# A change to a kernel

A Trainium2 kernel in raw Bass. Each change is traced through the code before it is run; then its result is given, and at the end why.

## The inputs

From the reference program:

~~~python
kernel_name = 'mk_gnn_ffn_d2_gnn_r32_44c3b0'
~~~

The reference program's inputs, by name, type and shape:

~~~text
x: float32 [3125, 256]
src: int32 [53125]
dst: int32 [53125]
edge_attr_64: float32 [53125, 64]
L0_gnn_Wq: float32 [256, 256]
L0_gnn_Wk: float32 [256, 256]
L0_gnn_Wv: float32 [256, 256]
L0_gnn_We: float32 [64, 8]
L0_gnn_Wo: float32 [256, 256]
L0_gnn_bo: float32 [256]
L0_ffn_W1: float32 [256, 1024]
L0_ffn_b1: float32 [1024]
L0_ffn_Wg: float32 [1024, 8]
L0_ffn_bg: float32 [8]
L0_ffn_Wd: float32 [8, 1024, 256]
L0_ffn_bd: float32 [8, 256]
L1_gnn_W1: float32 [256, 256]
L1_gnn_W2: float32 [256, 256]
L1_gnn_b: float32 [256]
L1_ffn_Wr: float32 [256, 8]
L1_ffn_br: float32 [8]
L1_ffn_ln_g: float32 [8, 256]
L1_ffn_ln_b: float32 [8, 256]
L1_ffn_W1: float32 [8, 256, 1024]
L1_ffn_b1: float32 [8, 1024]
L1_ffn_W2: float32 [8, 1024, 256]
L1_ffn_b2: float32 [8, 256]
~~~

## The kernel

This version passes the check below. Parts that the changes do not touch are left out, as marked.

~~~python
from contextlib import ExitStack
import concourse.bass as bass
from concourse import mybir
F32 = mybir.dt.float32
BF16 = mybir.dt.bfloat16
I32 = mybir.dt.int32
ALU = mybir.AluOpType
ACT = mybir.ActivationFunctionType
AX = mybir.AxisListType
N_NODES, D = 3125, 256
N_EDGES, ED = 53125, 64
H, DH = 8, 32
X, C = 8, 1024
P = 125
T = N_NODES // P
G = 5
NG = T // G
E = 128
# ... lines 19 to 23 left out
GI = 4
# ... lines 25 to 34 left out
S = 128
# ... lines 36 to 55 left out
def build(nc, x, src, dst, edge_attr_64, L0_gnn_Wq, L0_gnn_Wk, L0_gnn_Wv, L0_gnn_We, L0_gnn_Wo, L0_gnn_bo,
# ... lines 57 to 65 left out
    def sem(name):
        return top.enter_context(nc.semaphore(name))
# ... lines 68 to 71 left out
    with top:
# ... lines 73 to 90 left out
        iota_row = sb(top, "iota_row", [E, P])
        before = sb(top, "before", [E, E])
# ... lines 93 to 122 left out
        dve_order = Order(sem("dve_order"))
# ... lines 124 to 189 left out
        with ExitStack() as st:
# ... lines 191 to 285 left out
            def _(pool):
# ... lines 287 to 302 left out
                nc.gpsimd.iota(iota_row[:], pattern=[[1, P]], base=0, channel_multiplier=0,
# ... lines 304 to 480 left out
            def _(v):
# ... lines 482 to 537 left out
                nc.vector.memset(end_i[96:E, :], 0)
                nc.vector.memset(local_g[:], 0.0)
                nc.vector.memset(base_g[:], 0)
                link(nc.vector.memset(src_t[:], 0))
                v.wait_ge(s_dst, 48)
                nc.vector.tensor_copy(prev_f[:], prev_i[:])
                link(nc.vector.tensor_copy(dst_f[:], dst_i[:]))
                link(nc.vector.tensor_tensor(same[:, 1:J], dst_f[:, 1:J], dst_f[:, 0:J - 1], ALU.is_equal))
                nc.vector.tensor_tensor(begins[:, 0:1], dst_f[:, 0:1], prev_f[:], ALU.not_equal)
                link(nc.vector.tensor_scalar(begins[:, 1:J], same[:, 1:J], -1.0, 1.0, ALU.mult, ALU.add))
                nc.vector.tensor_tensor_scan(rank_e[:], begins[:], begins[:], 0.0, ALU.add, ALU.max).then_inc(s_run, 1)
                deviations(0, 1)
                v.wait_ge(s_runpre, 1)
                link(nc.vector.tensor_copy(run_pre[:], psR[0:E, 0, 0:1]))
                nc.vector.tensor_scalar(rank_e[:], rank_e[:], run_pre[:, 0:1], -1.0, ALU.add, ALU.add).then_inc(s_rank, 1)
                v.wait_ge(s_num, 2)
                link(nc.vector.tensor_scalar(sel[:], node_row, prev_f[:, 0:1], None, ALU.is_ge))
                nc.vector.scalar_tensor_tensor(sel[:], node_row, dst_f[:, J - 1:J], sel[:], ALU.is_lt, ALU.mult)
                link(nc.vector.tensor_scalar(dst_hi[:], dst_i[:], 7, 7, ALU.logical_shift_right, ALU.logical_shift_left))
                link(nc.vector.tensor_copy(dst_h[:], dst_hi[:]))
                link(nc.vector.tensor_tensor(dst_l[:], dst_f[:], dst_h[:], ALU.subtract))
                v.sem_inc(s_sel, 1)
                deviations(1, 3)
                v.wait_ge(s_const, 10)
                ends(range(3 * G))
                deviations(3, NG)
                ends(range(3 * G, T))
                v.wait_ge(s_rowe, T + 2)
                nc.vector.scalar_tensor_tensor(end_f[:], psP[0:P, 2 * T:3 * T], float(J), end_f[:], ALU.mult, ALU.add).then_inc(s_end, 1)
                degrees()
                places()
                v.wait_ge(s_klo, 2)
                second_part(2)
                v.wait_ge(s_src, 32)
                nc.vector.tensor_copy(src_gf[:], src_g[:]).then_inc(s_srcf, 1)
                third_part(2)
                v.wait_ge(s_rankd, 16)
                link(nc.vector.tensor_scalar(base_f[:], by_tile(rank_g)[:, :, 0], -(R - 1) / 2, 1.0 / R, ALU.add, ALU.mult))
                link(nc.vector.tensor_scalar(base_f[:], base_f[:], MAGIC, None, ALU.add))
                link(nc.vector.tensor_scalar(base_f[:], base_f[:], MAGIC, None, ALU.subtract))
                nc.vector.tensor_copy(base_g[:, 0:G], base_f[:]).then_inc(s_local, 1)
                link(nc.vector.tensor_scalar(base_p[:], base_f[:], float(R), None, ALU.mult))
                nc.vector.tensor_tensor(by_tile(local_g)[:, :, 0:ET], by_tile(rank_g), base_p[:].unsqueeze(2).to_broadcast([NK, G, ET]),
                                        ALU.subtract).then_inc(s_local, 1)
                second_part(3)
                third_part(3)
                v.wait_ge(s_srcT, 1)
                nc.vector.tensor_copy(src_t[0:ET, 0:NK], psT[0:ET, 0, 0:J].rearrange("p (u k) -> p k u", u=G)).then_inc(s_srck, 1)
                second_part(4)
                third_part(4)
        score = sb(top, "score", [E, H, J])
        s_eaz = sem1("ea_zeroed")
        s_webd, s_ea = sem1("we_loaded"), [sem1(f"ea{g}_loaded") for g in range(GI)]
        s_loc = [sem1(f"locals{g}_loaded") for g in range(GI)]
        s_kp = [sem1(f"k_parts{n}_loaded") for n in range(5)]
        s_free, s_ead, s_eae, s_es, s_esk = (sem1(n) for n in ("rows_free", "ea_turned", "ea_fetched", "edge_score_done",
                                                       "edge_score_kept"))
        s_oh, s_ohu, s_cnt, s_webz, s_cntz = (sem1(n) for n in ("onehots_made", "onehots_used", "counts_done", "we_zeroed",
                                                       "zero_lhs"))
        s_kt, s_kabs, s_kta, s_kx, s_kfree, s_dT, s_dk, s_dst1 = (sem1(n) for n in (
            "k_onehots", "k_distances", "k_onehots_act", "k_expanded", "k_banks_free", "dots_turned", "dots_kept", "dots_stored"))
        with ExitStack() as st:
            we2 = sb(st, "we2", [2 * ED, 2 * H])
            kp = sb(st, "kp", [3 * R, KB, D], BF16)
            loc = sb(st, "loc", [3 * R, GI, G * E], BF16)
            k_at = sb(st, "k_at", [3 * R, CB])
            k_neg = sb(st, "k_neg", [3 * R, CB])
            part_of = sb(st, "part_of", [3 * R, 2])
            dist = sb(st, "dist", [3 * R, CB - CD, G * E], BF16)
            oh_k = sb(st, "oh_k", [3 * R, 2, CB, G * E], BF16)
            ea = sb(st, "ea", [E, GI, G * ED])
            eaT = sb(st, "eaT", [128, GI, 3 * E])
            dots = sb(st, "dots", [E, H, J])
            lo = sb(st, "lo", [E, J])
            hi = sb(st, "hi", [E, J])
            src_f = sb(st, "src_f", [E, J])
            oh_lo = sb(st, "oh_lo", [E, GI, G, P], BF16)
            oh_hi = sb(st, "oh_hi", [E, GI, G, T], BF16)
            zb = sb(st, "zb", [P, P], BF16)
            psE = ps(st, "psE1", [128, 2, 512])
# ... lines 618 to 623 stand in the diff
            K_GROUPS = (0, 1, 2, 3, 4)
            K_ENDS = [min(KB, g * G * ET // R + CB) for g in K_GROUPS[1:]] + [KB]
            K_SLOT = (0, 1, 0, 1)
            BANKS = ((0, 2), (2, 4), (4, G))
            CH = 112
            CHUNKS = [(a, min(a + CH, J)) for a in range(0, J, CH)]
            turned = sb(st, "dots_turned", [CH, len(CHUNKS) - 1, H, ET])
            turned_last = qr[:].rearrange("p g u d -> p (g u d)")[:, 0:H * ET].rearrange("p (h q) -> p h q", h=H)
            TURNS = tuple((-(-b // G) // GI + 1, c) for c, (a, b) in enumerate(CHUNKS[:-1]))
            HEADS = ((0, 3), (3, 6), (6, H))
            def load_k(eng, n):
                a, b = (K_ENDS[n - 1] if n else 0), K_ENDS[n]
                for c in range(3):
                    eng.dma_start(kp[c * R:(c + 1) * R, a:b, :],
                                  k_rows[a * R:b * R, c * D:(c + 1) * D].rearrange("(b r) d -> r b d", r=R)).then_inc(s_kp[n], 16)
            @block.sync
            def _(sp):
                def load_ea(i, g, tail):
                    at = bass.ds((i * GI * G + g * G) * ED, G * ED)
                    sp.wait_ge(s_ead, i * GI + g + 1)
                    sp.dma_start(ea[0:112, g, :], eav[0:112, at]).then_inc(s_ea[g], 16)
                    sp.dma_start(ea[112:FULL, g, :], eav[112:FULL, at]).then_inc(s_ea[g], 16)
                    if tail:
                        sp.dma_start(ea[FULL:FULL + 1, g, :], ear[:, at]).then_inc(s_ea[g], 16)
                    else:
                        sp.sem_inc(s_ea[g], 16)
                def load_locals(i, g, reused=True):
                    if reused:
                        sp.wait_ge(s_kt, i * GI + g + 2)
                        sp.wait_ge(s_kta, i * GI + g + 2)
                    sp.dma_start(loc[:, (g + 1) % GI, :], locals_[bass.ds((i * GI + g + 1) * G * E, G * E)]
                                 .partition_broadcast(3 * R)).then_inc(s_loc[(g + 1) % GI], 16)
                last_i, last_g = REST // G // GI, REST // G % GI
                sp.dma_start(loc[:, 0, :], locals_[0:G * E].partition_broadcast(3 * R)).then_inc(s_loc[0], 16)
                sp.wait_ge(s_eaz, 1)
                load_ea(0, 0, True)
                load_k(sp, 0)
                sp.wait_ge(s_eaz, 2)
                for g in range(1, GI):
                    load_locals(0, g - 1, reused=False)
                    load_ea(0, g, True)
                    load_k(sp, g)
                load_k(sp, GI)
                load_locals(0, GI - 1)
                with sp.Fori(1, last_i) as i:
                    for g in range(GI):
                        load_ea(i, g, True)
                        load_locals(i, g)
                for g in range(GI):
                    load_ea(last_i, g, g < last_g)
                    load_locals(last_i, g)
                with sp.Fori(last_i + 1, EITER) as i:
                    for g in range(GI):
                        load_ea(i, g, False)
                        load_locals(i, g)
                sp.wait_ge(s_dk, len(HEADS) * len(TURNS))
                for c, (a, b) in enumerate(CHUNKS[:-1]):
                    sp.dma_start(dot_rows[:, a * ET:b * ET].rearrange("h (t q) -> t h q", q=ET), turned[:, c]).then_inc(s_dst1, 16)
                a, b = CHUNKS[-1]
                for part in range(2):
                    heads = slice(part * H // 2, (part + 1) * H // 2)
                    sp.wait_ge(s_dk, len(HEADS) * len(TURNS) + part + 1)
                    sp.dma_start(dot_rows[heads, a * ET:b * ET].rearrange("h (t q) -> t h q", q=ET), turned_last[0:b - a, heads, :])\
                      .then_inc(s_dst1, 16)
                sp.wait_ge(s_dst1, 16 * (len(CHUNKS) + 1))
            @block.gpsimd
            def _(pool):
                for n in range(AHEAD, NK):
                    if n >= GQ:
                        pool.wait_ge(s_free, n - GQ + 1)
                    for u in range(G):
                        nc.gpsimd.indirect_dma_start(out=qr[:, n % GQ, u, :], out_offset=None, in_=q_rows,
                                                     in_offset=bass.IndirectOffsetOnAxis(ap=src_t[:, n, u:u + 1], axis=0))\
                          .then_inc(s_got[n % GQ], 16)
                for s in sems0:
                    pool.sem_clear(s)
            @block.scalar
            def _(act):
                act.wait_ge(s_webz, 1)
                act.dma_start(we2[0:ED, 0:H], L0_gnn_We).then_inc(s_webd, 16)
                act.dma_start(we2[ED:2 * ED, H:2 * H], L0_gnn_We).then_inc(s_webd, 16)
                act.sem_inc(s_eae, GI)
                act.sem_inc(s_esk, GI)
                def k_onehots(slot, k_slot, turn):
                    act.wait_ge(s_loc[slot], 16 * (turn + 1))
                    act.wait_ge(s_kta, turn * GI + slot + GI)
                    act.sem_inc(carrier, 1)
                    for c in range(CD, CB):
                        last = nc.scalar.activation(dist[:, c - CD, :], loc[:, slot, :], ACT.Abs, bias=k_neg[:, c:c + 1])
                    last.then_inc(s_kabs, 1)
                    act.wait_ge(s_kabs, turn * GI + slot + 1)
                    act.sem_inc(carrier, 1)
                    nc.scalar.activation(oh_k[:, k_slot, CD:CB, :], dist[:], ACT.Relu, bias=ones[0:3 * R, 0:1], scale=-1.0)\
                      .then_inc(s_kta, 1)
                act.sem_inc(s_kta, GI)
                act.wait_ge(s_kt, 1)
                k_onehots(0, K_SLOT[0], 0)
                def groups(i, chunk):
                    for g in range(GI):
                        act.wait_ge(s_ead, i * GI + g + 1 + GI)
                        nc.scalar.activation(eaT[:, g, 0:2 * E], psE[:, g % 2, 0:2 * E], ACT.Copy)
                        nc.scalar.activation(eaT[0:ED, g, 2 * E:3 * E], psE[0:ED, g % 2, 2 * E:3 * E], ACT.Copy)\
                          .then_inc(s_eae, 1)
                        k_onehots((g + 1) % GI, K_SLOT[(g + 1) % GI], i + (g + 1) // GI)
                        act.wait_ge(s_es, i * GI + g + 1)
                        act.sem_inc(carrier, 1)
                        if chunk is not None and g < len(HEADS):
                            a, b = HEADS[g]
                            nc.scalar.activation(turned[:, chunk, a:b, :].rearrange("t h q -> t (h q)"),
                                                 psS[0:CH, g % 2, G * H:G * H + (b - a) * ET], ACT.Copy).then_inc(s_dk, 1)
                        nc.scalar.activation(score[:, :, bass.ds(i * GI * G + g * G, G)].rearrange("p h u -> p u h"),
                                             psS[:, g % 2, 0:G * H].rearrange("p (u h) -> p u h", h=H), ACT.Copy)\
                          .then_inc(s_esk, 1)
                begin = 0
                for turn, chunk in TURNS:
                    with act.Fori(begin, turn) as i:
                        groups(i, None)
                    groups(turn, chunk)
                    begin = turn + 1
                with act.Fori(begin, EITER) as i:
                    groups(i, None)
                a, b = CHUNKS[-1]
                for part in range(2):
                    act.wait_ge(s_dT, part + 1)
                    nc.scalar.activation(turned_last[0:b - a, part * H // 2:(part + 1) * H // 2, :].rearrange("t h q -> t (h q)"),
                                         psK[0:b - a, part, 0:H // 2 * ET], ACT.Copy).then_inc(s_dk, 1)
# ... lines 750 to 758 stand in the diff
                        base_i[0:1, bass.ds(i * GI * BW + g * BW, G)], engines=[mybir.EngineType.PE], min_val=0, max_val=KB - CB,
                        skip_runtime_bounds_check_because="a base is a rank below N_NODES, rounded down to its row of R ranks")[1]
                def turn_attributes(i, g):
                    pe.wait_ge(s_ea[g], 48 * (i + 1))
                    pe.wait_ge(s_eae, i * GI + previous_use(g, 2, GI) + 1 + GI)
                    for n in range(3):
                        w = min(128, G * ED - n * 128)
                        last = nc.tensor.transpose(psE[0:w, g % 2, n * E:(n + 1) * E], ea[:, g, n * 128:n * 128 + w], ident[:])
                    last.then_inc(s_ead, 1)
                def expand(i, g, first, first_turn):
                    pe.wait_ge(s_kt, i * GI + g + 1 + GI)
                    pe.wait_ge(s_kta, i * GI + g + 1 + GI)
                    if first_turn:
                        pe.wait_ge(s_kp[g], 48)
                    elif g == 0:
                        pe.wait_ge(s_kp[GI], 48)
                    for m, (a, b) in enumerate(BANKS):
                        pe.wait_ge(s_kfree, (i * GI + g) * 3 + m + 1)
                        for u in range(a, b):
                            for c in range(CB):
                                last = nc.tensor.matmul(psK[:, m, (u - a) * D:(u - a + 1) * D],
                                                        oh_k[:, K_SLOT[g], c, u * E:(u + 1) * E],
                                                        kp[:, bass.ds(first[u] + c, 1), :].rearrange("p a d -> p (a d)"),
                                                        start=(c == 0), stop=(c == CB - 1))
                        last.then_inc(s_kx, 1)
                def edge_scores(i, g, chunk):
                    pe.wait_ge(s_eae, i * GI + g + 1 + GI)
                    pe.wait_ge(s_esk, i * GI + previous_use(g, 2, GI) + 1 + GI)
                    for n in range(3):
                        w = min(128, G * ED - n * 128)
                        last = nc.tensor.matmul(psS[:, g % 2, n * 2 * H:n * 2 * H + w // ED * H],
                                                eaT[0:w, g, n * E:(n + 1) * E], we2[0:w, 0:w // ED * H],
                                                start=True, stop=True)
                    if chunk is not None and g < len(HEADS):
                        a, b = CHUNKS[chunk]
                        pe.wait_ge(s_free, -(-b // G))
                        for n, h in enumerate(range(*HEADS[g])):
                            last = nc.tensor.transpose(psS[0:CH, g % 2, G * H + n * ET:G * H + (n + 1) * ET], dots[0:ET, h, a:b],
                                                       ident[0:ET, 0:ET])
                    last.then_inc(s_es, 1)
                def count_sources(i, g):
                    pe.wait_ge(s_oh, i * GI + g + 1)
                    for u in range(G):
                        last = nc.tensor.matmul(psC[0:P, 0:T], oh_lo[:, g, u, :], oh_hi[:, g, u, :], start=False, stop=False,
                                                skip_group_check=True)
                    last.then_inc(s_ohu, 1)
                def groups(i, chunk=None, first_turn=False, last_turn=False):
                    first = named_bases(i, 0)
                    for g in range(GI):
                        expand(i, g, first, first_turn)
                        if g + 1 < GI:
                            first = named_bases(i, g + 1)
                            turn_attributes(i, g + 1)
                        elif not last_turn:
                            turn_attributes(i + 1, 0)
                        edge_scores(i, g, chunk)
                        count_sources(i, g)
                turn_attributes(0, 0)
                groups(0, first_turn=True)
                begin = 1
                for turn, chunk in TURNS:
                    with pe.Fori(begin, turn) as i:
                        groups(i)
                    groups(turn, chunk)
                    begin = turn + 1
                with pe.Fori(begin, EITER - 1) as i:
                    groups(i)
                groups(EITER - 1, last_turn=True)
                nc.tensor.matmul(psC[0:P, 0:T], zb[:], zb[:, 0:T], start=False, stop=True,
                                 skip_group_check=True).then_inc(s_cnt, 1)
                pe.wait_ge(s_free, NK)
                a, b = CHUNKS[-1]
                for part in range(2):
                    for n in range(H // 2):
                        last = nc.tensor.transpose(psK[0:b - a, part, n * ET:(n + 1) * ET], dots[0:ET, part * H // 2 + n, a:b],
                                                   ident[0:ET, 0:ET])
                    last.then_inc(s_dT, 1)
            @block.vector
            def _(v):
                def k_onehots(slot, k_slot, turn):
                    v.wait_ge(s_loc[slot], 16 * (turn + 1))
                    for c in range(CD):
                        last = nc.vector.tensor_scalar(oh_k[:, k_slot, c, :], loc[:, slot, :], k_at[:, c:c + 1], None, ALU.is_equal)
                    last.then_inc(s_kt, 1)
# ... lines 843 to 848 stand in the diff
                dve_order.link(v, last)
                for n in range(2):
                    dve_order.link(v, nc.vector.tensor_scalar(k_at[:], rank_p[:] if n == 0 else k_at[:], part_of[:, n:n + 1], None, ALU.add))
                dve_order.link(v, nc.vector.tensor_copy(src_f[:], src_i[:]))
                dve_order.link(v, nc.vector.tensor_scalar(lo[:], src_f[:], -float(P // 2), 1.0 / P, ALU.add, ALU.mult))
                dve_order.link(v, nc.vector.tensor_scalar(hi[:], lo[:], MAGIC, None, ALU.add))
                dve_order.link(v, nc.vector.tensor_scalar(hi[:], hi[:], MAGIC, None, ALU.subtract))
                dve_order.link(v, nc.vector.scalar_tensor_tensor(lo[:], hi[:], -float(P), src_f[:], ALU.mult, ALU.add))
                dve_order.link(v, nc.vector.tensor_scalar(k_neg[:], k_at[:], -1.0, None, ALU.mult))
                v.sem_inc(s_kt, GI)
                v.sem_inc(s_kfree, 3)
                k_onehots(0, K_SLOT[0], 0)
                for n in range(NK):
# ... lines 862 to 870 stand in the diff
                        v.wait_ge(s_kx, n * 3 + m + 1)
                        nc.vector.tensor_tensor(row[:, a:b].rearrange("p u d -> p (u d)"), row[:, a:b].rearrange("p u d -> p (u d)"),
                                                psK[:, m, 0:(b - a) * D], ALU.mult).then_inc(s_kfree, 1)
                    v.wait_ge(s_kfree, n * 3 + 6)
                    nc.vector.tensor_reduce(dots[:, :, at].rearrange("p h u -> p u h"),
                                            row.rearrange("p u (h d) -> p u h d", h=H), AX.X, ALU.add).then_inc(s_free, 1)
                v.wait_ge(s_cnt, 1)
                dve_order.link(v, nc.vector.tensor_copy(counts[:, 0, :], psC[0:P, 0:T]))
                dve_order.link(v, nc.vector.tensor_scalar(counts[0:1, 0, 0:1], counts[0:1, 0, 0:1], -float(PADS), None, ALU.add))
        qr_ctx.close()
        for s in sems0:
            nc.release_semaphore(s)
        x_sb = sb(top, "x_sb", [P, T, D])
        carry_on = sb(top, "carry_on", [E, T, P])
        over = sb(top, "over", [P, T, H])
        attn = sb(top, "attn", [P, T, H])
        s_next, s_rows, s_cont = sem("next_loaded"), sem("heads_tails"), sem("carry_on_made")
        s_rowsT, s_lr, s_lrT = (sem(n) for n in ("rows_turned", "reach_made", "reach_turned"))
        v_ctx = ExitStack()
        v_sb = sb(v_ctx, "v_sb", [P, T, D])
        wo = sb(v_ctx, "wo", [128, KD, D])
        w1 = sb(v_ctx, "w1_3", [128, KD, C])
        wg = sb(v_ctx, "wg", [128, KC, X])
        s_w3 = sem("w3_loaded")
        den = sb(v_ctx, "den", [E, T, H])
        s_wv, s_v0, s_v0e = sem("v_w_loaded"), sem("v0_done"), sem("v0_fetched")
        s_dot = [sem(f"dots{n}_loaded") for n in range(4)]
        s_xback, s_targets, s_m, s_ex, s_sums, s_sumst, s_over = (sem(n) for n in (
            "x_back", "targets_ready", "shifted", "exp_done", "sums_ready", "sums_stored", "over_done"))
        with ExitStack() as st:
            fmax = sb(st, "fmax", [E, H, J])
            rmax = sb(st, "rmax", [E, H, J])
            sums = sb(st, "sums", [E, J, H])
            next_i = sb(st, "next_i", [E, 1], I32)
            next_f = sb(st, "next_f", [E, 1])
            key = sb(st, "key", [E, 2])
            first_of = sb(st, "first_of", [E, T])
            away = sb(st, "away", [E, T])
            highest = sb(st, "highest", [E, H])
            drop = sb(st, "drop", [E, H])
            held = sb(st, "held", [E, H])
            apart = sb(st, "apart", [E, J + 1])
            first = sb(st, "first", [E, J])
            cols = sb(st, "cols", [E, 4, H])
            row = sb(st, "row", [H, 4, E])
            gap = sb(st, "gap", [H, 3, E])
            ext = sb(st, "ext", [H, 4, E])
            reach = sb(st, "reach", [E, 2, H])
            dot = sb(st, "dot", [E, H, J])
            bo = sb(st, "bo", [P, D])
            w_v = sb(st, "w_v", [128, KD, D])
            psV = ps(st, "psV2", [128, 2, 512])
            psR = ps(st, "psR2", [128, 512])
            psL = ps(st, "psL2", [128, 512])
            psO = ps(st, "psO2", [128, 512])
            block = st.enter_context(nc.Block(no_gpsimd_drain=True))
            TAIL, HEAD, FIRST, LAST = range(4)
            EARLY_V = 20
            @block.sync
            def _(sp):
                for n in range(4):
                    sp.dma_start(dot[:, 2 * n:2 * n + 2, :], dot_rows[2 * n:2 * n + 2].rearrange("h (p j) -> p h j", p=E)).then_inc(s_dot[n], 16)
                sp.wait_ge(s_next, 1)
                sp.dma_start(next_i[0:FULL - 1, :], dst[0:FULL * J].rearrange("(p j) -> p j", p=FULL)[1:FULL, 0:1],
                             allow_slow_non_contiguous=True).then_inc(s_next, 16)
                sp.dma_start(next_i[FULL - 1:FULL, :], dst[FULL * J:FULL * J + 1].rearrange("(p j) -> p j", p=1),
                             allow_slow_non_contiguous=True).then_inc(s_next, 16)
                for n in range(4):
                    sp.wait_ge(s_dot[n], 16)
                for a, b in HALVES:
                    sp.dma_start(x_sb[a:b], rows_of_tiles(x)[a:b]).then_inc(s_xback, 16)
                sp.dma_start(bo[:], L0_gnn_bo.partition_broadcast(P)).then_inc(s_xback, 16)
                sp.dma_start(wo[:], L0_gnn_Wo.rearrange("(k p) d -> p k d", p=128)).then_inc(s_w3, 16)
                sp.dma_start(w1[:], L0_ffn_W1.rearrange("(k p) d -> p k d", p=128)).then_inc(s_w3, 16)
                sp.dma_start(wg[:], L0_ffn_Wg.rearrange("(k p) d -> p k d", p=128)).then_inc(s_w3, 16)
                sp.dma_start(gate_b[:], L0_ffn_bg.partition_broadcast(P)).then_inc(s_w3, 16)
                sp.wait_ge(s_sums, 1)
                sp.dma_start(expsum_rows.rearrange("(p j) h -> p (j h)", p=E), sums[:].rearrange("p j h -> p (j h)")).then_inc(s_sumst, 16)
                sp.wait_ge(s_sumst, 16)
            @block.gpsimd
# ... lines 951 to 961 left out
            def _(act):
# ... lines 963 to 973 left out
                for t in range(T):
                    last = nc.scalar.activation(carry_on[:, t, :], iota_row[:], ACT.Abs, bias=away[:, t:t + 1])
# ... lines 976 to 1006 left out
            def _(v):
# ... lines 1008 to 1026 left out
                nc.vector.tensor_copy(cols[:, FIRST, :], dst_f[:, 0:1].to_broadcast([E, H]))
                nc.vector.tensor_copy(cols[:, LAST, :], dst_f[:, J - 1:J].to_broadcast([E, H])).then_inc(s_rows, 1)
# ... lines 1029 to 1066 left out
                link(nc.vector.tensor_tensor(x_sb[:], x_sb[:], bo[:].unsqueeze(1).to_broadcast([P, T, D]), ALU.add))
# ... lines 1068 to 1092 left out
        with ExitStack() as st:
# ... lines 1094 to 1111 left out
            def _(sp):
                sp.dma_start(sum1[N_NODES:N_NODES + 2 * S], x[0:2 * S]).then_inc(s_base[1], 16)
                sp.wait_ge(s_root3, 1)
                sp.dma_start(rows_of_tiles(base0[:, D:D + 1]), rsq_deg[:].unsqueeze(2), allow_slow_non_contiguous=True).then_inc(s_base[0], 16)
# ... lines 1116 to 1139 left out
            def _(v):
                def weights(i):
# ... lines 1142 to 1144 left out
                    link(nc.vector.tensor_tensor(den[0:P, tiles], den[0:P, tiles], has_in[:, tiles].unsqueeze(2)
                                                 .to_broadcast([P, G, H]), ALU.mult))
# ... lines 1147 to 1150 left out
                def weigh(i):
# ... lines 1152 to 1154 left out
                    nc.vector.tensor_tensor(tile_a[:].rearrange("p u (h d) -> p (u h) d", h=H),
                                            v_sb[:, tiles, :].rearrange("p u (h d) -> p (u h) d", h=H),
                                            attn[:, tiles, :].rearrange("p u h -> p (u h)").unsqueeze(2)
                                            .to_broadcast([P, G * H, DH]), ALU.mult).then_inc(s_agg, 1)
# ... lines 1159 to 1323 left out
        def route(name, picks, n_blocks, done, ahead):
# ... lines 1325 to 1330 left out
            with ExitStack() as st:
# ... lines 1332 to 1335 left out
                    both = sb(st, name + "both", [P, T, X])
# ... lines 1337 to 1376 left out
                def _(sp):
# ... lines 1378 to 1386 left out
                    if picks == 1:
# ... lines 1388 to 1394 left out
                        sp.dma_start(rows_of_tiles(base0[:, D + 1:D + 2]), gate[:, 0, :].unsqueeze(2), allow_slow_non_contiguous=True)\
# ... lines 1396 to 1467 left out
                def _(v):
                    link = lambda ins: dve_order.link(v, ins)
                    over_e = lambda c: col[:, c, :].unsqueeze(2).to_broadcast([P, T, X])
                    link(nc.vector.memset(one_row[:], 1.0))
                    link(nc.vector.tensor_scalar(p_num[:], node_f[:, 0:1], 1.0, None, ALU.add))
                    if picks == 1:
                        link(nc.vector.tensor_tensor(logits[:], logits[:], gate_b[:].unsqueeze(1).to_broadcast([P, T, X]), ALU.add))
# ... lines 1475 to 1481 left out
                        link(nc.vector.tensor_tensor(work[:], prob[:], gate[:, 0, :].unsqueeze(2).to_broadcast([P, T, X]), ALU.is_equal))
# ... lines 1483 to 1495 left out
                    link(nc.vector.tensor_tensor(full[:], run[:, T - 1, :].unsqueeze(2).to_broadcast([P, X, T]), step[:], ALU.is_gt))
# ... lines 1497 to 1502 left out
                    link(nc.vector.tensor_tensor(run[:], run[:], nblk[:, 0, :].unsqueeze(1).to_broadcast([P, T, X]), ALU.add))
# ... lines 1504 to 1511 left out
                    over_n = lambda a, k, n: a[:, k, :].unsqueeze(2).to_broadcast([P, T, n])
                    over_t = lambda a, n: a[:].unsqueeze(1).to_broadcast([P, T, n])
                    for k in range(picks):
# ... lines 1515 to 1520 left out
                        if n:
                            link(nc.vector.tensor_tensor(in_slot[:, k, 0:n], at_f[:, k, 0:n].unsqueeze(2).to_broadcast([P, n, S]),
                                                         row_s[:].unsqueeze(1).to_broadcast([P, n, S]), ALU.is_equal))
                        v.sem_inc(s_onehot, 1)
                    link(nc.vector.tensor_tensor(b_of[:], b_of[:], nblk[0:1, 1, :].unsqueeze(1)
                                                 .to_broadcast([1, n_blocks, X]), ALU.is_ge))
# ... lines 1527 to 1545 left out
        def experts(name, n_blocks, tok, s_tok, total, s_base, W1, W2, b2, own_w1):
# ... lines 1547 to 1554 left out
            with ExitStack() as st:
# ... lines 1556 to 1577 left out
                def _(sp):
# ... lines 1579 to 1586 left out
                    def load_w2(b, s, at):
# ... lines 1588 to 1591 left out
                        sp.dma_start(b2r[s][:], b2[bass.ds(e, 1), :].to_broadcast([S, D])).then_inc(s_w2[s], 16)
# ... lines 1593 to 1807 left out
        def first_experts(n_blocks):
# ... lines 1809 to 1815 left out
            with ExitStack() as st:
# ... lines 1817 to 1828 left out
                def _(sp):
                    with sp.Fori(0, turns) as t:
                        for s in range(2):
                            e = sp.value_load(block_e[0:1, bass.ds(t * 2 + s, 1)], min_val=0, max_val=X - 1)
                            sp.wait_ge(s_ye, t * 2 + s + 1)
                            sp.dma_start(b2r[s][:], L0_ffn_bd[bass.ds(e, 1), :].to_broadcast([S, D])).then_inc(s_b2[s], 16)
# ... lines 1835 to 1968 left out
        with ExitStack() as st:
# ... lines 1970 to 2022 left out
            def _(v):
# ... lines 2024 to 2033 left out
                def one_hots(k):
                    v.wait_ge(s_named7, k + 1)
                    nc.vector.tensor_tensor(onehot[:, k % 2], psP[0:P, k % 2, D:D + E].unsqueeze(1).to_broadcast([P, T, E]),
                                            node_f[:].unsqueeze(2).to_broadcast([P, T, E]), ALU.is_equal).then_inc(s_oh7, 1)
# ... lines 2038 to 2083 left out
            def _(act):
# ... lines 2085 to 2096 left out
                def widen(k):
                    if k >= CR:
                        act.wait_ge(s_named7, k - CR + 1)
                    nc.scalar.activation(col_wide[:, k % CR, :], cols7[:, k:k + 1].to_broadcast([E, P]), ACT.Copy).then_inc(s_colb, 1)
# ... lines 2101 to 2157 left out
        with ExitStack() as st:
# ... lines 2159 to 2182 left out
            psC = ps(st, "psC8", [128, 2, 512])
# ... lines 2184 to 2213 left out
            def _(v):
                link = lambda ins: dve_order.link(v, ins)
                def join(i):
                    v.wait_ge(s_group[i], 2 * GATHER)
                    for m, (a, b) in enumerate(PAIRS):
                        n = i * 3 + m
                        v.wait_ge(s_carried, n + 1)
                        nc.vector.tensor_tensor(gr[:, i * G + a:i * G + b, :].rearrange("p u d -> p (u d)"),
                                                gr[:, i * G + a:i * G + b, :].rearrange("p u d -> p (u d)"),
                                                psC[0:P, n % 2, 0:(b - a) * D], ALU.add).then_inc(s_joined, 1)
# ... lines 2224 to 2230 left out
                def embedding(i):
                    v.wait_ge(s_e8, i + 1)
                    for m, (a, b) in enumerate(PAIRS):
                        nc.vector.tensor_tensor(gr[:, i * G + a:i * G + b, :],
                                                psO[0:P, m, 0:(b - a) * D].rearrange("p (u d) -> p u d", d=D),
                                                bn[:].unsqueeze(1).to_broadcast([P, b - a, D]), ALU.add).then_inc(s_ef, 1)
# ... lines 2237 to 2268 left out
                def top_two(n, part):
                    at = tiles_of(part)
                    size = at.stop - at.start
                    wide = lambda a: a.unsqueeze(2).to_broadcast([P, size, X])
                    prob, work, both = prob8[:, at], work8[:, at], both8[:, at]
                    v.wait_ge(s_lg8e, part[-1] + 1)
                    link(nc.vector.tensor_tensor(logits[:, at], logits[:, at], gate_b[:].unsqueeze(1).to_broadcast([P, size, X]), ALU.add))
# ... lines 2276 to 2292 left out
                    link(nc.vector.tensor_tensor(gate[:, :, at], gate[:, :, at], col8[:, 2, at].unsqueeze(1).to_broadcast([P, 2, size]),
# ... lines 2294 to 2325 left out
            def _(act):
# ... lines 2327 to 2346 left out
                def keep_logits(i):
                    act.wait_ge(s_lg8, i + 1)
                    nc.scalar.activation(logits[:, i * G:(i + 1) * G, :].rearrange("p u e -> p (u e)"), psC[0:P, i % 2, 0:G * X], ACT.Copy)\
# ... lines 2350 to 2401 left out
            def _(pe):
                def carry(i):
                    for m, (a, b) in enumerate(PAIRS):
# ... lines 2405 to 2407 left out
                        for u in range(a, b):
                            last = nc.tensor.matmul(psC[0:P, n % 2, (u - a) * D:(u - a + 1) * D], carry_on[:, i * G + u, :],
# ... lines 2410 to 2434 left out
                def route_logits(i):
# ... lines 2436 to 2438 left out
                    for u in range(G):
                        for k in range(KD):
                            last = nc.tensor.matmul(psC[0:P, i % 2, u * X:(u + 1) * X], tN[i % 2][:, u * KD + k, :], wr[:, k, :],
# ... lines 2442 to 2501 left out
~~~

## The check

Each version is built for the chip and then run in the instruction-level simulator with its race detector on. The run must end, and the outputs must be finite and agree with the reference within bounds. A version can fail by a data race, a semaphore race, a deadlock, NaN or inf, wrong values, a read of memory that it has not written, or a refusal by the build. The simulator fills memory that was never written with NaN and refuses most reads of bytes that still belong to an earlier tile. The race detector takes semaphore waits and drains, with what follows from them, as order. Queue order serves between TensorE's matmuls and transposes, except in the row-tile case below; on another engine it does not order a compute instruction's write after an earlier compute instruction's read, whatever the distance. It also counts as data races, when nothing orders them, two engines on one PSUM bank and 32-partition quadrant, reads included; two matmuls from different row tiles of one tiling mode into one bank and quadrant; and two Pool instructions in which different Q7 cores both read or both write the same 16 partitions, the cores being counted from each operand's start partition. A wait on an engine's compute instruction covers its earlier compute instructions. Most reads of SBUF or PSUM bytes last written under another tensor's name are refused, padding included.

## Change 1, to the kernel above

~~~diff
--- before.py
+++ after.py
@@ -618,6 +618,7 @@
             psS = ps(st, "psS1", [128, 2, 512])
             psC = ps(st, "psC1", [128, 512])
             psK = ps(st, "psK1", [128, 3, 512])
+            iota_ps = psC[0:E, 128:128 + P]
             block = st.enter_context(nc.Block(no_gpsimd_drain=True))
             eav = edge_attr_64[0:FULL * J].rearrange("(p j) f -> p (j f)", p=FULL)
             ear = edge_attr_64[FULL * J:N_EDGES].rearrange("(p j) f -> p (j f)", p=1)
@@ -750,9 +751,9 @@
             @block.tensor
             def _(pe):
                 pe.sem_inc(s_ead, GI)
-                pe.sem_inc(s_ohu, GI)
-                pe.wait_ge(s_cntz, 1)
-                nc.tensor.matmul(psC[0:P, 0:T], zb[:], zb[:, 0:T], start=True, stop=False, skip_group_check=True)
+                pe.wait_ge(s_cntz, 2)
+                nc.tensor.matmul(psC[0:P, 0:T], zb[:], zb[:, 0:T], start=True, stop=False, skip_group_check=True)\
+                  .then_inc(s_ohu, 1)
                 pe.wait_ge(s_webd, 32)
                 def named_bases(i, g):
                     return nc.values_load_multi_w_load_instructions(
@@ -843,6 +844,7 @@
                 nc.vector.memset(we2[:], 0.0).then_inc(s_webz, 1)
                 nc.vector.memset(ea[:, 0, :], 0.0).then_inc(s_eaz, 1)
                 nc.vector.memset(zb[:], 0.0).then_inc(s_cntz, 1)
+                nc.vector.tensor_copy(iota_ps, iota_row[:]).then_inc(s_cntz, 1)
                 nc.vector.memset(ea[:, 1:GI, :], 0.0).then_inc(s_eaz, 1)
                 for n in range(2):
                     last = nc.vector.tensor_scalar(part_of[:, n:n + 1], rank_p[:, 0:1], float((n + 1) * R), -float(R), ALU.is_ge, ALU.mult)
@@ -862,9 +864,9 @@
                     g, row, at = n % GI, qr[:, n % GQ], slice(n * G, (n + 1) * G)
                     k_onehots((n + 1) % GI, K_SLOT[(n + 1) % GI], (n + 1) // GI)
                     v.wait_ge(s_ohu, n + 1)
-                    nc.vector.tensor_tensor(oh_lo[:, g], iota_row[:].unsqueeze(1).to_broadcast([E, G, P]),
+                    nc.vector.tensor_tensor(oh_lo[:, g], iota_ps.unsqueeze(1).to_broadcast([E, G, P]),
                                             lo[:, at].unsqueeze(2).to_broadcast([E, G, P]), ALU.is_equal)
-                    nc.vector.tensor_tensor(oh_hi[:, g], iota_row[:, 0:T].unsqueeze(1).to_broadcast([E, G, T]),
+                    nc.vector.tensor_tensor(oh_hi[:, g], iota_ps[:, 0:T].unsqueeze(1).to_broadcast([E, G, T]),
                                             hi[:, at].unsqueeze(2).to_broadcast([E, G, T]), ALU.is_equal).then_inc(s_oh, 1)
                     v.wait_ge(s_got[n % GQ], G * 16 * (n // GQ + 1))
                     for m, (a, b) in enumerate(BANKS):
~~~

### Trace

1. The diff in order.
 - Hunk 1: new name `iota_ps = psC[0:E, 128:128 + P]`, fp32 columns 128 to 252 of psC's bank on 128 partitions.
 - Hunk 2: PE drops `pe.sem_inc(s_ohu, GI)`, raises the `s_cntz` wait from 1 to 2, and its opening matmul now increments `s_ohu` by 1.
 - Hunk 3: a DVE copy of `iota_row` into `iota_ps`, incrementing `s_cntz`.
 - Hunk 4: both one-hot instructions take `iota_ps` instead of `iota_row`.

2. Space and bounds. psC is `[128, 512]` fp32, 2 KiB, one bank. Column 252 is inside, and the counts use columns 0 to 24. No allocation is added; psE 2, psS 2, psC 1 and psK 3 banks still make 8. Closed.

3. Operands. The copy writes PSUM from VectorE, and the other uses of `iota_row` and of the iota values agree with an fp32 tile; a 4-byte write is what the Trainium skill's PSUM page requires. Each one-hot reads one PSUM tensor (`iota_ps`) and one SBUF tensor (`lo` or `hi`), within that page's limit of one PSUM tensor input. The bf16 output goes to SBUF. Both inputs start at partition 0. Indexing `iota_ps[:, 0:T]` reads columns 128 to 152, values 0 to 24. Legal.

4. Does the opening `start=True` matmul destroy the iota? It writes `psC[0:P, 0:T]`. The Trainium skill's PSUM page says that `first_mm` clears written-bits over the bank and touched quadrants, never data. Later matmuls address columns 0 to 24 only, so the iota columns are never accumulated or overwritten. They are read by DVE only, for which the bits do not matter. The bytes belong to psC by name. The counts start from that same zero matmul, so their values are unchanged.

5. First-trip order. DVE issues the zb memset (`s_cntz` 1) and then the copy (`s_cntz` 2). PE waits for 2, so zb is ready and the DVE access to the bank is over before the matmul. Its completion sets `s_ohu` to 1. DVE at n=0 runs `v.wait_ge(s_ohu, n + 1)`, needing 1. Thus copy, matmul and first one-hot form a chain, which also covers the same-engine read after write of the copy's output.

6. Can a DVE read of the bank meet a count matmul? `count_sources(n)` raises `s_ohu` to n+2.
 - n=0: the read needs 1, the opening matmul. PE's count 0 waits `s_oh` 1, raised by `oh_hi` of n=0; that wait covers the earlier `oh_lo`.
 - n=1: the read needs 2, count 0 complete. Count 1 waits `s_oh` 2.
 - n=40: the read needs 41, count 39 complete. Count 40 waits `s_oh` 41.
 - Last, n=NK-1: the read needs NK, the preceding count complete. The final count waits `s_oh` NK. The closing zb matmul follows it on PE, and the copy of `counts` waits `s_cnt`.
 The increment sits on the fifth matmul, and the TensorE page has matmuls completing in program order. Reads and writes alternate strictly. With the old GI credit they would have overlapped; that credit is gone. The four-deep `oh_lo` and `oh_hi` reuse is held more tightly than before.

7. Does the lost slack close a cycle? DVE n now needs count n-1. Before the wait it has made `k_onehots(n+1)`. PE's `expand(n)` needs `s_kt` n+5: 4 credits, one prologue and n loop trips, so it is met by DVE trip n-1. Its `s_kfree` need reaches 3n+3, the three credits plus trips up to n-1. So expand n does not need DVE trip n. DVE's `s_kx` waits need expand n, which precedes count n. PE's count n needs only DVE's one-hots n, issued before those waits. No ring.

8. Chunk turns: `edge_scores` waits `s_free` at `ceil(b/G)` while standing before count n. The turn is `ceil(b/G)//4 + 1`, so n is at least 4·turn, above `ceil(b/G)`. The DVE trips needed end at `ceil(b/G)-1`, below n, and their counts are already issued. Closed. ACT never waits on `s_ohu`; SP's waits refer to attributes turned and one-hots made for groups several back, unaffected. At start, the copy needs nothing from PE, so `s_cntz` 2 always arrives.

9. Is `s_ohu` ambiguous? All its increments are PE matmuls in order, and no clear is added. `s_cntz` has two DVE increments, and its waiter asks for both. No semaphore race.

10. `iota_row`'s writer is the Pool iota in an earlier block; the lines using its `s_const` order are partly left out. DVE does pass `v.wait_ge(s_const, 10)` in that block, and the old one-hots read the same tile. The printed lines show no rewrite near the copy. The block boundary's own code is not printed; nothing shown makes the DVE write to psC conflict with an earlier user.

11. Forecast: pass. The riskiest access is DVE reading `iota_ps` in the bank that PE accumulates into; `v.wait_ge(s_ohu, n + 1)` with the credit reduced to one closes one side, and `pe.wait_ge(s_oh, i * GI + g + 1)` the other.

Verdict before the run: it passes the check (chance of passing: 93 in 100).

### Result

The version passed the check. It also gave the right result on a Trainium2 chip.

## Why change 1 passed

A near version failed with a data race:

~~~text
PsumBankConflict: PSUM bank conflict (core 0): DVE WRITE(psC1) and the earlier PE WRITE(psC1) both use PSUM bank 4, partitions 0-31, and nothing orders them: the earlier instruction is PE instruction #240 and engine DVE is only synchronized with PE instructions through #239.
Prior Instruction I-3479 :  PE Matmult wait:S[zero_lhs]>=1 out=[dt.float32@psC1_set:[[512, 125], [1, 25]]] in=[dt.bfloat16@zb_set:[[125, 125], [1, 25]], dt.bfloat16@zb_set:[[125, 125], [1, 125]]] start_tensor_calc=True stop_tensor_calc=False tile_size=(128, 128) tile_position=(0, 0) 
[cut]
~~~

From that version to this one:

~~~diff
--- before.py
+++ after.py
@@ -752,7 +752,7 @@
             def _(pe):
                 pe.sem_inc(s_ead, GI)
-                pe.sem_inc(s_ohu, GI)
-                pe.wait_ge(s_cntz, 1)
-                nc.tensor.matmul(psC[0:P, 0:T], zb[:], zb[:, 0:T], start=True, stop=False, skip_group_check=True)
+                pe.wait_ge(s_cntz, 2)
+                nc.tensor.matmul(psC[0:P, 0:T], zb[:], zb[:, 0:T], start=True, stop=False, skip_group_check=True)\
+                  .then_inc(s_ohu, 1)
                 pe.wait_ge(s_webd, 32)
                 def named_bases(i, g):
@@ -845,4 +845,5 @@
                 nc.vector.memset(ea[:, 0, :], 0.0).then_inc(s_eaz, 1)
                 nc.vector.memset(zb[:], 0.0).then_inc(s_cntz, 1)
+                nc.vector.tensor_copy(iota_ps, iota_row[:]).then_inc(s_cntz, 1)
                 nc.vector.memset(ea[:, 1:GI, :], 0.0).then_inc(s_eaz, 1)
                 for n in range(2):
@@ -851,5 +852,4 @@
                 for n in range(2):
                     dve_order.link(v, nc.vector.tensor_scalar(k_at[:], rank_p[:] if n == 0 else k_at[:], part_of[:, n:n + 1], None, ALU.add))
-                nc.vector.tensor_copy(iota_ps, iota_row[:])
                 dve_order.link(v, nc.vector.tensor_copy(src_f[:], src_i[:]))
                 dve_order.link(v, nc.vector.tensor_scalar(lo[:], src_f[:], -float(P // 2), 1.0 / P, ALU.add, ALU.mult))
~~~

`iota_ps` shares psC's single bank with the count matmuls, so every DVE access there must be ordered against PE, whatever the columns. The likeliest break was the start. In the near version the copy stood after the `k_at` operations while PE waited only for `s_cntz` 1, which the zb memset supplies. The message names exactly this pair: the DVE write against the PE Matmult with `wait:S[zero_lhs]>=1`, the opening matmul on columns 0 to 24. Here the copy raises `s_cntz` to 2 and `pe.wait_ge(s_cntz, 2)` holds that matmul behind it.

The matmul's own `.then_inc(s_ohu, 1)` then releases `v.wait_ge(s_ohu, n + 1)` at n=0. With the bulk credit `pe.sem_inc(s_ohu, GI)` gone, trip n reads `iota_ps` only after count n-1, and PE's count n waits for `s_oh` n+1, raised after both reads. Under the old credit of 4, DVE could have read the bank during counts; the message stops at the earlier pair, so that second conflict is not run.

The rule, from the PSUM page, the check and the message, is that two engines may not use one bank and quadrant unordered. The iota data survives because `start=True` clears written-bits, not data, as the PSUM page states.

The trace in hindsight. The forecast was right. Steps 5 and 6 decided it: copy, opening matmul and first one-hot form a chain, then reads and counts alternate. Recounted, trip 40 needs 1 + 40 = 41 on `s_ohu`, and `expand(n)` needs `s_kt` 4 + 1 + n = n+5 and `s_kfree` at most 3n+3, both met before DVE trip n waits on `s_kx`. For the first chunk, b=112 gives 23 groups and turn 6, so n is at least 24. Step 10 rested on left-out lines for the block boundary and the order of `iota_row`'s write; the pass settles those doubts for the check, and the chip's result was right as well.

To carry over. When a constant is moved into a PSUM bank that another engine accumulates into, check that its write precedes that engine's first write by a semaphore, and that any advance credit which lets reads overlap the accumulation is removed without closing a cycle.
